# A change to a kernel

A Trainium2 kernel in raw Bass. Each change is traced through the code before it is run; then its result is given, and at the end why.

## The inputs

From the reference program:

~~~python
kernel_name = 'mk_macaron_d1_jaxref_r4_d1dc18'
~~~

The reference program's inputs, by name, type and shape:

~~~text
L0_attn_x: float32 [16, 512, 256]
L0_attn_Wq: float32 [256, 256]
L0_attn_bq: float32 [256]
L0_attn_Wk: float32 [256, 256]
L0_attn_bk: float32 [256]
L0_attn_Wv: float32 [256, 256]
L0_attn_bv: float32 [256]
L0_attn_Wo: float32 [256, 256]
L0_attn_bo: float32 [256]
L0_ffn_sim_matrix: float32 [256, 16]
L0_ffn_gates: float32 [16]
L0_ffn_q_proj: float32 [16, 256, 64]
L0_ffn_k_proj: float32 [16, 256, 64]
L0_ffn_v_proj: float32 [16, 256, 64]
L0_ffn_o_proj: float32 [16, 64, 256]
~~~

## The kernel

This version passes the check below. Parts that the changes do not touch are left out, as marked.

~~~python
from contextlib import ExitStack
import concourse.bass as bass
from concourse import mybir
F32 = mybir.dt.float32
ALU = mybir.AluOpType
ACT = mybir.ActivationFunctionType
ds = bass.ds
P = 128
NB, T, D = 16, 512, 256
KC = D // P
TPB = T // P
TILES = NB * TPB
H, HD = 16, D // 16
HG = 4
GROUPS = H // HG
STEPS = NB * GROUPS
UNITS = HG * TPB
E, ED = 16, 64
QKV = 3 * ED
TOPK = 31
ROUNDS = (TOPK + 7) // 8
LAST = TOPK - 8 * (ROUNDS - 1) - 1
SLOTS = 16
RING = 8
TOP_LAG, EXP_LAG, OUT_LAG, CTX_LAG = 3, 4, 5, 6
LAG_B = 5
LAG_A = 5
RINGX = 12
CHUNKS = E // 2
CTXW = HG * (HD + 1)
BIG = 3.0e38
MASKED = -1.0e30
START = {"a": 3, "b": 0}
BANK = {
    "ctxT": (-1, 2), "x": (0, 1), "hT": (2, 1), "lg": (2, 2),
    "ch0": (6, 2), "ch1": (7, 1), "ch2": (7, 2), "ch3": (8, 1), "ch4": (8, 2), "ch5": (9, 1), "ch6": (9, 2),
    "ch7": (10, 1), "qkT": (11, 1), "sc": (11, 2), "pT": (15, 1), "pv": (15, 2), "mixT0": (16, 1),
    "mixT1": (16, 2), "y": (17, 1), "xn": (18, 2),
}
ONLY_A, ONLY_B = ("ctxT", "x"), ("xn",)
def fill(job, key, t, last=False):
    keys = [k for k in BANK if k not in (ONLY_B if job == "a" else ONLY_A)]
    def time(k):
        return 2 * BANK[k][0] + BANK[k][1]
    own = keys.index(key)
    after = 0 if last else sum(time(k) + 2 * SLOTS < time(key) for k in keys)
    still = 0 if isinstance(t, int) and t == 0 else sum(time(k) - 2 * SLOTS > time(key) for k in keys)
    return t * len(keys) + (own + after - still)
def fills(job):
    return TILES * (len(BANK) - len(ONLY_B if job == "a" else ONLY_A))
def build(nc, x, wqk, bqk, wv, bv, wo, bo, sim, gates, wf, wof, out):
    with ExitStack() as ctx:
        def sb(name, *shape):
            return ctx.enter_context(nc.sbuf_tensor(name, list(shape), F32))
        def bank(name):
            return ctx.enter_context(nc.psum_tensor(name, [P, 512], F32))
        def sem(name):
            return ctx.enter_context(nc.semaphore(name))
        ident = sb("ident", P, P)
# ... lines 60 to 62 left out
        minus_one = sb("minus_one", P, E)
# ... lines 64 to 80 left out
        QT = sb("QT", P, T)
        KT = sb("KT", P, T)
        VT = sb("VT", HG * HD, T)
        V1 = sb("V1", P, TPB, HG, 2 * HD)
        cT = sb("cT", P, P)
        S = sb("S", P, RING, T)
        W = sb("W", P, 2, T)
        M8 = sb("M8", P, RING, 8 * ROUNDS)
        NM = sb("NM", P, RING, 1)
        MK = sb("MK", P, T)
        EX = sb("EX", P, 2, T)
        PR = sb("PR", P, 4, T)
        PTs = sb("PTs", P, 2, T)
        ctxr = sb("ctxr", P, 2, GROUPS, TPB * CTXW)
        x1r = sb("x1r", P, RINGX * D)
        crec = sb("crec", P, GROUPS, HG)
        ctxn = sb("ctxn", P, GROUPS, HG, HD)
        ctxT = sb("ctxT", P, KC, P)
# ... lines 99 to 146 left out
        jobs = {n: Job(n) for n in "ab"}
        for n, J in jobs.items():
# ... lines 149 to 164 left out
        xn = sb("xn", P, D)
        pS = [bank("pS0"), bank("pS1")]
        pT = [bank("pT0"), bank("pT1")]
        pO = bank("pO")
        pG = bank("pG")
# ... lines 170 to 182 left out
        s_kp, s_ke = sem("s_kp"), sem("s_ke")
        s_vt, s_vte = sem("s_vt"), sem("s_vte")
        s_vp, s_ve = sem("s_vp"), sem("s_ve")
        s_sc = sem("s_sc")
        s_ev = sem("s_ev")
        s_tk = sem("s_tk")
        s_nm = sem("s_nm")
        s_ex = sem("s_ex")
        s_ge = sem("s_ge")
        s_pr = sem("s_pr")
        s_prd = sem("s_prd")
        s_pt = sem("s_pt")
        s_pe = sem("s_pe")
        s_pv = sem("s_pv")
        s_oc = sem("s_oc")
        s_ot = sem("s_ot")
        s_o = sem("s_o")
        PASSES = 2 * ROUNDS - 1
        TH = 8 * (ROUNDS - 1) + LAST
        block = ctx.enter_context(nc.Block())
        def wait(eng, s, v):
            if not isinstance(v, int) or v > 0:
                eng.wait_ge(s, v)
        def held(eng, *counts):
            for s, v in counts:
                wait(eng, s, v)
            eng.sem_inc(s_passed[eng.engine], 1)
        def emit(eng, step):
            none = (None, None)
            step(eng, None, False, False, none, (0, None), None)
            with eng.Fori(1, LAG_B - 1) as t:
                step(eng, None, False, False, none, (t, t - 1), None)
            step(eng, None, False, False, none, (LAG_B - 1, LAG_B - 2), 0)
            step(eng, 0, True, False, none, (LAG_B, LAG_B - 1), 1)
            with eng.Fori(1, LAG_A) as s:
                step(eng, s, True, True, none, (s + LAG_B, s + LAG_B - 1), s + 1)
            s = LAG_A
            step(eng, s, True, True, (0, None), (s + LAG_B, s + LAG_B - 1), s + 1)
            with eng.Fori(LAG_A + 1, STEPS - LAG_B) as s:
                step(eng, s, True, True, (s - LAG_A, s - LAG_A - 1), (s + LAG_B, s + LAG_B - 1), s + 1)
            s = STEPS - LAG_B
            step(eng, s, True, True, (s - LAG_A, s - LAG_A - 1), (None, TILES - 1), s + 1)
            with eng.Fori(STEPS - LAG_B + 1, STEPS) as s:
                step(eng, s, True, True, (s - LAG_A, s - LAG_A - 1), none, s + 1)
            step(eng, STEPS, False, True, (STEPS - LAG_A, STEPS - LAG_A - 1), none, None)
            with eng.Fori(STEPS + 1 - LAG_A, TILES) as t:
                step(eng, None, False, False, (t, t - 1), none, None)
            step(eng, None, False, False, (None, TILES - 1), none, None)
        def both(a, b, j):
            out = []
            for n, (t, before) in (("a", a), ("b", b)):
                if before is not None:
                    out.append((jobs[n], before, j - START[n] + SLOTS, t is None))
                if t is not None:
                    out.append((jobs[n], t, j - START[n], False))
            return out
        def masked(eng, s, l):
            if l < 0:
                s, l = s - 1, l + UNITS
            if isinstance(s, int) and s < 0:
                return
            if l % HG == HG - 1:
                wait(eng, s_prd, s * TPB + (l // HG + 1))
            else:
                wait(eng, s_pr, s * (UNITS - TPB) + (l // HG * (HG - 1) + l % HG + 1))
        def lagged(s, j, lag, attn, prev):
            if (j >= lag and not attn) or (j < lag and not prev):
                return None
            return s * UNITS + (j - lag)
        x_t = x.rearrange("b (n p) d -> (b n) p d", p=P)
        out_t = out.rearrange("b (n p) d -> (b n) p d", p=P)
        LOADS = 6
        @block.sync
        def _(sp):
# ... lines 257 to 263 left out
            def step(sp, s, attn, prev, a, b, nx):
                if nx is not None:
                    wait(sp, s_ke, nx)
                    wait(sp, s_vte, nx)
                    sp.dma_start(wqk_cur[:], wqk[ds(nx % GROUPS, 1)].rearrange("a p c m -> p (a c) m")
                                 ).then_inc(s_w, 16)
                    sp.dma_start(wv_cur[:], wv[ds(nx % GROUPS, 1)].rearrange("a p c m -> p (a c) m")
                                 ).then_inc(s_w, 16)
                    sp.dma_start(bv_cur[:], bv[ds(nx % GROUPS, 1)].rearrange("a p c -> p (a c)")
                                 ).then_inc(s_w, 16)
                    sp.dma_start(bqk_cur[:], bqk[ds(nx % GROUPS, 1)].rearrange("a p c -> p (a c)")
                                 ).then_inc(s_w, 16)
                    wait(sp, s_vt, nx)
                    nb = nx // GROUPS
                    last = isinstance(s, int) and s >= STEPS - LAG_B or (
                        s is not None and not isinstance(s, int) and s.min_val >= STEPS - LAG_B)
                    sp.wait_ge(jobs["b"].sem["read"],
                               fills("b") if last else fill("b", "xn", nb * TPB + TPB - 1) + 1)
                    sp.dma_start(xnT[:], xnT_all[:, ds((nb % 2) * KC * T, KC * T)]
                                 .rearrange("p (c t) -> p c t", c=KC)).then_inc(s_xc, 16)
                t, before = b
                if t is not None:
                    J = jobs["b"]
                    if before is not None:
                        sp.wait_ge(J.sem["full"], fill("b", "y", before) + 1)
                    sp.dma_start(J.x[:, ds((t + 1) % 2 * D, D)], x_t[ds((t + 1) % TILES, 1)]
                                 .rearrange("a p d -> (a p) d")).then_inc(J.sem["x_in"], 16)
                t, before = a
                if before is not None:
                    J = jobs["a"]
                    sp.wait_ge(J.sem["read"], fill("a", "y", before, t is None) + 1)
                    sp.dma_start(out_t[ds(before, 1)].rearrange("a p d -> (a p) d"), y[:]
                                 ).then_inc(J.sem["out_st"], 16)
# ... lines 297 to 300 left out
        def _(pe):
# ... lines 302 to 313 left out
            def x_add(F, two, src, t, ring):
                return nc.tensor.matmul(F[:, 0:D], (ident2 if two else ident)[:], src[:, ds((t % ring) * D, D)],
                                        start=False, stop=True)
            def ffn(J, t, r, part, last):
                q = J.sem
                F = J.F
# ... lines 320 to 386 left out
            def step(pe, s, attn, prev, a, b, nx):
                for j in range(SLOTS):
                    qt, hh = divmod(j, HG)
                    if attn:
                        u = s * UNITS + j
                        if j == 0:
                            pe.wait_ge(s_ke, s + 1)
                        wait(pe, s_ev, u - 1)
                        r0 = 32 * hh
                        nc.tensor.matmul(pS[j % 2][:], QT[r0:r0 + HD, qt * P:(qt + 1) * P], KT[r0:r0 + HD, :],
# ... lines 397 to 400 left out
                    if u is not None:
                        lj = (j - OUT_LAG) % SLOTS
                        masked(pe, s, j - OUT_LAG)
                        wait(pe, s_pe, u - 1)
                        for c in range(TPB):
                            mm = nc.tensor.transpose(pT[lj % 2][:, c * P:(c + 1) * P],
                                                     PR[:, lj % 4, c * P:(c + 1) * P], ident[:])
                        mm.then_inc(s_pt, 1)
                    if lagged(s, j, CTX_LAG, attn, prev) is not None and (j - CTX_LAG) % HG == HG - 1:
                        lq = (j - CTX_LAG) % SLOTS // HG
                        n = (s if j >= CTX_LAG else s - 1) * TPB + lq
                        pe.wait_ge(s_oc, n + 1)
                        wait(pe, s_o, n)
                        if lq == 2:
                            pe.wait_ge(s_ke, s + 1)
                        elif attn:
                            pe.wait_ge(s_ve, s + 1)
                        nc.tensor.transpose(pG[:, 0:P], cT[:], ident[:]).then_inc(s_ot, 1)
                    for J, t, r, last in both(a, b, j):
                        ffn(J, t, r, 2, last)
                    if attn and j == 4:
                        held(pe, (s_vte, s + 1))
                        w = HG * HD
                        for n in range(TPB):
                            mm = nc.tensor.transpose(pG[:, n * w:(n + 1) * w], VT[:, n * P:(n + 1) * P],
                                                     ident[0:w, 0:w])
                        mm.then_inc(s_vp, 1)
                    if u is not None:
                        lq, lh = divmod(lj, HG)
                        if lj == 0:
                            pe.wait_ge(s_ve, s + 1)
                        if lh == 0:
                            wait(pe, s_oc, (s if j >= OUT_LAG else s - 1) * TPB + lq)
                        pe.wait_ge(s_pe, u + 1)
                        for c in range(TPB):
                            mm = nc.tensor.matmul(pO[32 * lh:32 * lh + 32, 0:P], V1[:, c, lh, :],
                                                  PTs[:, lj % 2, c * P:(c + 1) * P],
                                                  start=c == 0, stop=c == TPB - 1)
                        mm.then_inc(s_pv, 1)
                    if attn and j == 3:
                        pe.wait_ge(s_ke, s + 1)
                        wait(pe, s_o, s * TPB - 1)
                        for c in range(KC):
                            mm = nc.tensor.matmul(pG[0:HG * HD, :], wv_cur[:, c, :], xnT[:, c, :],
                                                  start=c == 0, stop=c == KC - 1)
                        mm.then_inc(s_vt, 1)
                    if nx is not None and j == 14:
                        pe.wait_ge(s_w, 64 * (nx + 1))
                        pe.wait_ge(s_xc, 16 * (nx + 1))
                        if attn:
                            pe.wait_ge(s_o, s * TPB + 2)
                        for c in range(KC):
                            mm = nc.tensor.matmul(pG[:, :], wqk_cur[:, c, :], xnT[:, c, :], start=c == 0,
                                                  stop=c == KC - 1)
# ... lines 455 to 463 left out
        def _(act):
# ... lines 465 to 468 left out
            def ffn(J, t, r, part, last):
                q = J.sem
                F = J.F
                x_now = J.x[:, ds((t % 2) * D, D)]
                if J.n == "b" and (r, part) == (0, 1):
                    held(act, (q["x_in"], (t + 1) * 16))
                    nc.scalar.activation(J.junk[:], x_now, ACT.Copy, accum_out=J.sm[:]).then_inc(q["x_sum"], 1)
                if (r, part) == (0, 2):
                    held(act, (q["x_mean"], t + 1))
                    nc.scalar.activation(J.junk[:], x_now, ACT.Square, bias=J.mn[:], accum_out=J.vs[:]
                                         ).then_inc(q["x_sq"], 1)
                if (r, part) == (1, 2):
                    held(act, (q["x_bias"], t + 1))
                    nc.scalar.activation(J.h[:], x_now, ACT.Identity, scale=J.rstd[:], bias=J.nmr[:]
                                         ).then_inc(q["h_norm"], 1)
                    act.wait_ge(q["h_norm"], t + 1)
                    nc.scalar.activation(J.junk[:], J.h[:], ACT.Square, accum_out=J.ss[:]).then_inc(q["h_sq"], 1)
                if (r, part) == (5, 2):
                    act.wait_ge(q["gate"], 7 * t + 7)
                    nc.scalar.activation(J.eg[:], J.RL[:], ACT.Exp, bias=J.nv[:]).then_inc(q["gate_exp"], 1)
                if (r, part) == (6, 1):
                    act.wait_ge(q["gate_em"], t + 1)
                    nc.scalar.activation(J.junk[:, 0:E], J.em[:], ACT.Copy, accum_out=J.gs[:]
                                         ).then_inc(q["gate_sum"], 1)
                if (r, part) == (14, 2):
                    act.wait_ge(q["sc_nmax"], t + 1)
                    nc.scalar.activation(J.Pf[:], J.Sr[:], ACT.Exp, bias=J.nm[:], scale=ED ** -0.5,
                                         accum_out=J.rs[:]).then_inc(q["sc_exp"], 1)
                if J.n == "b" and (r, part) == (17, 2):
                    held(act, (q["y_mean"], t + 1))
                    nc.scalar.activation(J.junk[:], x1r[:, ds((t % RINGX) * D, D)], ACT.Square, bias=mny[:],
                                         accum_out=vsy[:]).then_inc(q["y_sq"], 1)
                if J.n == "b" and (r, part) == (18, 1):
                    held(act, (q["y_bias"], t + 1))
                    nc.scalar.activation(xn[:], x1r[:, ds((t % RINGX) * D, D)], ACT.Identity, scale=rstdx[:],
                                         bias=nmrx[:]).then_inc(q["xn_norm"], 1)
                key = [k for k in BANK if BANK[k] == (r, part) and k not in (ONLY_B if J.n == "a" else ONLY_A)]
                if not key:
# ... lines 507 to 556 left out
            def step(act, s, attn, prev, a, b, nx):
                for j in range(SLOTS):
                    if attn:
                        u = s * UNITS + j
                        act.wait_ge(s_sc, u + 1)
                        masked(act, s, j - RING)
                        nc.scalar.copy(S[:, j % RING, :], pS[j % 2][:]).then_inc(s_ev, 1)
                    u = lagged(s, j, EXP_LAG, attn, prev)
                    if u is not None:
                        lj = (j - EXP_LAG) % SLOTS
                        act.wait_ge(s_nm, u + 1)
                        masked(act, s, j - EXP_LAG - 2)
                        nc.scalar.activation(EX[:, lj % 2, :], S[:, lj % RING, :], ACT.Exp, bias=NM[:, lj % RING, :],
                                             scale=HD ** -0.5).then_inc(s_ex, 1)
                    for J, t, r, last in both(a, b, j):
                        ffn(J, t, r, 1, last)
                    u = lagged(s, j, OUT_LAG, attn, prev)
                    if u is not None:
                        lj = (j - OUT_LAG) % SLOTS
                        act.wait_ge(s_pt, u + 1)
                        wait(act, s_pv, u - 1)
                        nc.scalar.copy(PTs[:, lj % 2, :], pT[lj % 2][:]).then_inc(s_pe, 1)
                    if lagged(s, j, CTX_LAG, attn, prev) is not None and (j - CTX_LAG) % HG == HG - 1:
                        lq = (j - CTX_LAG) % SLOTS // HG
                        ls = s if j >= CTX_LAG else s - 1
                        if not isinstance(ls, int) and ls.min_val >= LAG_A or isinstance(ls, int) and ls >= LAG_A:
                            act.wait_ge(jobs["a"].sem["ctx_norm"], ls - LAG_A + 1)
                        act.wait_ge(s_ot, ls * TPB + lq + 1)
                        nc.scalar.copy(ctxr[:, ds((ls // GROUPS) % 2, 1), ds(ls % GROUPS, 1),
                                            lq * CTXW:(lq + 1) * CTXW].rearrange("p a g (h e) -> p (a g h) e", h=HG),
                                       pG[:, 0:P].rearrange("p (h e) -> p h e", h=HG)[:, :, 0:HD + 1]
                                       ).then_inc(s_o, 1)
                    for J, t, r, last in both(a, b, j):
                        ffn(J, t, r, 2, last)
                    if u is not None and lj % HG == HG - 1:
                        n = (s if j >= OUT_LAG else s - 1) * TPB + lj // HG
                        act.wait_ge(s_pv, u + 1)
                        wait(act, s_ot, n)
                        nc.scalar.copy(cT[:], pO[:, 0:P]).then_inc(s_oc, 1)
                    if attn and j == 3:
                        act.wait_ge(s_vt, s + 1)
                        nc.scalar.activation(VT[:], pG[0:HG * HD, :], ACT.Identity, bias=bv_cur[:]).then_inc(s_vte, 1)
                    if attn and j == 4:
                        act.wait_ge(s_vp, s + 1)
                        wait(act, s_pv, s * UNITS)
                        nc.scalar.copy(V1[:, :, :, 0:HD],
                                       pG[:, 0:D].rearrange("p (n h d) -> p n h d", n=TPB, h=HG)).then_inc(s_ve, 1)
                    if nx is not None and j == 15:
                        act.wait_ge(s_qp, nx + 1)
                        if attn:
                            act.wait_ge(s_sc, (s + 1) * UNITS)
                        nc.scalar.activation(QT[:], pG[:], ACT.Identity, bias=bqk_cur[:, 0:1]).then_inc(s_qe, 1)
                        act.wait_ge(s_kp, nx + 1)
                        nc.scalar.activation(KT[:], pG[:], ACT.Identity, bias=bqk_cur[:, 1:2]).then_inc(s_ke, 1)
            emit(act, step)
        @block.vector
        def _(dve):
# ... lines 614 to 616 left out
            for n in "ab":
                J = jobs[n]
# ... lines 619 to 635 left out
            nc.vector.memset(M8[:], 0.0).then_inc(s_ini, 1)
            dve.wait_ge(s_ini, 4)
            dve.wait_ge(s_cst, 3)
            nc.vector.memset(M8[:], 0.0).then_inc(s_const, 1)
            dve.wait_ge(s_sig, 1)
            def ffn(J, t, r, last):
                q = J.sem
                if r == 4:
                    wait(dve, q["read"], fill(J.n, "lg", t) + 1)
                    nc.vector.tensor_tensor(J.L[:], J.Lr[:], sig[:], ALU.subtract).then_inc(q["lg"], 1)
                    held(dve, (q["lg"], t + 1))
                    nc.vector.max(J.v8[:], J.L[:]).then_inc(q["lg_top"], 1)
                    dve.wait_ge(q["lg_top"], t + 1)
                    nc.vector.tensor_copy(J.mr8[:, 0:2], J.v8[:, 0:2]).then_inc(q["lg_pair"], 1)
                    held(dve, (q["lg_pair"], t + 1))
                    nc.vector.match_replace(J.R[:], J.mr8[:], J.L[:], -BIG).then_inc(q["lg_repl"], 1)
                if r == 13:
                    held(dve, (q["read"], fill(J.n, "sc", t) + 1))
                    nc.vector.reduce_max(J.mxr[:], J.Sr[:], axis=mybir.AxisListType.X).then_inc(q["sc_max"], 1)
            def keep(s, j, attn, prev):
                v = lagged(s, j, EXP_LAG, attn, prev)
                l = (j - EXP_LAG) % SLOTS
                if v is None or l % HG != HG - 1:
                    return
                dve.wait_ge(s_ex, v + 1)
                wait(dve, s_pt, v - 3)
                nc.vector.scalar_tensor_tensor(
                    out=PR[:, l % 4, :], in0=S[:, l % RING, :], scalar=M8[:, l % RING, TH:TH + 1],
                    in1=EX[:, l % 2, :], op0=ALU.is_ge, op1=ALU.mult).then_inc(s_prd, 1)
            def step(dve, s, attn, prev, a, b, nx):
                for j in range(SLOTS):
                    u = lagged(s, j, TOP_LAG, attn, prev)
                    if u is not None and j % 2 == 1:
                        done = u * PASSES
                        src = [S[:, (j - TOP_LAG + i) % RING, :] for i in range(2)]
                        for k in range(PASSES):
                            if k == 4:
                                keep(s, j, attn, prev)
                            for i in range(2):
                                m = M8[:, (j - TOP_LAG + i) % RING, k // 2 * 8:k // 2 * 8 + 8]
                                if k == 0:
                                    held(dve, (s_ev, u + i + 1))
                                else:
                                    held(dve, (s_tk, done + 2 * k + i - 1))
                                if k % 2 == 0:
                                    nc.vector.max(m, src[i]).then_inc(s_tk, 1)
                                else:
                                    to = W[:, i, :]
                                    nc.vector.match_replace(to, m, src[i], -BIG).then_inc(s_tk, 1)
                                    src[i] = to
                    elif u is None and prev and j < EXP_LAG:
                        dve.wait_ge(s_tk, s * UNITS * PASSES)
                        keep(s, j, attn, prev)
                    for J, t, r, last in both(a, b, j):
                        ffn(J, t, r, last)
            emit(dve, step)
        @block.gpsimd
        def _(pool):
            nc.gpsimd.memset(ident[:], 0.0).then_inc(s_cst, 1)
            nc.gpsimd.memset(ones[:], 1.0)
            nc.gpsimd.memset(minus_half[:], -0.5)
# ... lines 697 to 708 left out
            def rstd(src, v1, v2, op1, op2, guarded, out, src_ready, guard_ready, out_ready, t):
                held(pool, (src_ready, t + 1))
                ops = (op1,) if op2 is None else (op1, op2)
                nc.gpsimd.tensor_scalar(guarded[:], src[:], v1, v2, *ops).then_inc(guard_ready, 1)
                pool.wait_ge(guard_ready, t + 1)
                nc.gpsimd.tensor_tensor(out[:], guarded[:], minus_half[:, 0:1], ALU.pow).then_inc(out_ready, 1)
            def ffn(J, t, r, last):
                q = J.sem
                if J.n == "a" and r == -2:
                    held(pool, (s_o, (t // TPB) * (GROUPS * TPB) + GROUPS * TPB))
                    c = ctxr[:, ds((t // TPB) % 2, 1), :, ds((t % TPB) * CTXW, CTXW)].rearrange(
                        "p a g (h e) -> p (a g) h e", h=HG)
                    nc.gpsimd.tensor_tensor(crec[:], c[:, :, :, HD],
                                            minus_one[:].rearrange("p (g h) -> p g h", g=GROUPS), ALU.pow
                                            ).then_inc(q["ctx_rec"], 1)
                    held(pool, (q["ctx_rec"], t + 1))
                    nc.gpsimd.tensor_tensor(ctxn[:], c[:, :, :, 0:HD],
                                            crec[:].unsqueeze(3).broadcast_to([P, GROUPS, HG, HD]),
                                            ALU.mult).then_inc(q["ctx_norm"], 1)
                if r == 0:
                    held(pool, (q["x_sum"], t + 1) if J.n == "b" else (q["read"], fill("a", "x", t) + 1))
# ... lines 730 to 749 left out
                if r == 6:
                    pool.wait_ge(q["gate"], 7 * t + 7)
                    pool.wait_ge(q["gate_exp"], t + 1)
                    nc.gpsimd.tensor_tensor(J.em[:], J.eg[:], J.mk[:], ALU.mult).then_inc(q["gate_em"], 1)
                    pool.wait_ge(q["gate_sum"], t + 1)
                    pool.wait_ge(q["gate_sum"], t + 1)
                    nc.gpsimd.tensor_tensor(J.rgs[:], J.gs[:], minus_one[:, 0:1], ALU.pow).then_inc(q["gate_rec"], 1)
                    held(pool, (q["gate_rec"], t + 1))
                    nc.gpsimd.tensor_scalar(J.rw[:], J.em[:], J.rgs[:], None, ALU.mult).then_inc(q["rw"], 1)
                if r in (8, 9, 10):
                    k = r - 7
                    pool.wait_ge(q["read"], fill(J.n, f"ch{2 * k + 1}", t) + 1)
                    if k > 1:
                        pool.wait_ge(q["qkv_add"], 4 * t + k - 1)
                    nc.gpsimd.tensor_tensor(J.MX[:, 0:4, :], J.MX[:, 0:4, :], J.MX[:, 4 * k:4 * k + 4, :], ALU.add
                                            ).then_inc(q["qkv_add"], 1)
                if r == 10:
                    pool.wait_ge(q["qkv_add"], 4 * t + 3)
                    nc.gpsimd.tensor_tensor(J.MX[:, 0:2, :], J.MX[:, 0:2, :], J.MX[:, 2:4, :], ALU.add
                                            ).then_inc(q["qkv_add"], 1)
# ... lines 770 to 772 left out
                    nc.gpsimd.tensor_tensor(J.vall[:, ds(t % TPB, 1), :].rearrange("p a d -> p (a d)"),
                                            J.MX[:, 0, 2 * ED:QKV], J.MX[:, 1, 2 * ED:QKV], ALU.add
                                            ).then_inc(q["v_ready"], 1)
                if r == 14:
                    held(pool, (q["sc_max"], t + 1))
                    nc.gpsimd.tensor_scalar(J.nm[:], J.mxr[:], -ED ** -0.5, None, ALU.mult).then_inc(q["sc_nmax"], 1)
                if r == 15:
                    pool.wait_ge(q["sc_exp"], t + 1)
                    nc.gpsimd.tensor_tensor(J.rrs[:], J.rs[:], minus_one[:, 0:1], ALU.pow).then_inc(q["sc_rec"], 1)
                    held(pool, (q["sc_rec"], t + 1))
                    nc.gpsimd.tensor_scalar(J.rwn[:], J.rw[:], J.rrs[:], None, ALU.mult).then_inc(q["rw_sum"], 1)
                    pool.wait_ge(q["read"], fill(J.n, "pv", t, last) + 1)
                    pool.wait_ge(q["rw_sum"], t + 1)
                    nc.gpsimd.tensor_tensor(J.mix[:], J.att[:].unsqueeze(1).broadcast_to([P, E, ED]),
                                            J.rwn[:].unsqueeze(2).broadcast_to([P, E, ED]), ALU.mult
                                            ).then_inc(q["mix"], 1)
                if J.n == "b" and r == 17:
                    held(pool, (q["read"], fill("b", "y", t, last) + 1))
                    nc.gpsimd.tensor_scalar(mny[:], smy[:], -1.0 / D, None, ALU.mult).then_inc(q["y_mean"], 1)
                    rstd(vsy, 1.0 / D, 1e-5, ALU.mult, ALU.add, vex, rstdx, q["y_sq"], q["y_eps"], q["y_rstd"], t)
                    held(pool, (q["y_rstd"], t + 1))
                    nc.gpsimd.tensor_scalar(nmrx[:], mny[:], rstdx[:], None, ALU.mult).then_inc(q["y_bias"], 1)
            def step(pool, s, attn, prev, a, b, nx):
                for j in range(SLOTS):
                    u = lagged(s, j, OUT_LAG, attn, prev)
                    lj = (j - OUT_LAG) % SLOTS
                    if u is not None and lj % HG < HG - 1:
                        n = (s if j >= OUT_LAG else s - 1) * (UNITS - TPB) + (lj // HG * (HG - 1) + lj % HG)
                        held(pool, (s_pr, n), (s_tk, u * PASSES + (2 * PASSES - 1 if lj % 2 == 0 else PASSES)))
                        nc.gpsimd.tensor_scalar(MK[:], S[:, lj % RING, :], M8[:, lj % RING, TH:TH + 1], None,
                                                ALU.is_ge).then_inc(s_ge, 1)
                        pool.wait_ge(s_ge, n + 1)
                        pool.wait_ge(s_ex, u + 1)
                        wait(pool, s_pt, u - 3)
                        nc.gpsimd.tensor_tensor(PR[:, lj % 4, :], MK[:], EX[:, lj % 2, :], ALU.mult
                                                ).then_inc(s_pr, 1)
                    u = lagged(s, j, EXP_LAG, attn, prev)
                    if u is not None:
                        lj = (j - EXP_LAG) % SLOTS
                        held(pool, (s_tk, u * PASSES + 1 if lj % 2 == 0 else u * PASSES - PASSES + 2))
                        nc.gpsimd.tensor_scalar(NM[:, lj % RING, :], M8[:, lj % RING, 0:1], -HD ** -0.5, None,
                                                ALU.mult).then_inc(s_nm, 1)
                    for J, t, r, last in both(a, b, j):
                        ffn(J, t, r, last)
            emit(pool, step)
def kernel(**inputs):
# ... lines 819 to 826 left out
    def by_chunk(w):
        return w.reshape(-1, P, w.shape[-1]).transpose(1, 0, 2)
# ... lines 829 to 845 left out
    args = [nc.dram_tensor(f"in_{k}", a.shape, mybir.dt.from_np(a.dtype), kind="ExternalInput").ap()
            for k, a in arrays.items()]
    out = nc.dram_tensor("out_y", (NB, T, D), F32, kind="ExternalOutput").ap()
# ... lines 849 to 852 left out
~~~

## The check

Each version is built for the chip and then run in the instruction-level simulator with its race detector on. The run must end, and the outputs must be finite and agree with the reference within bounds. A version can fail by a data race, a semaphore race, a deadlock, NaN or inf, wrong values, a read of memory that it has not written, or a refusal by the build. The simulator fills memory that was never written with NaN and refuses most reads of bytes that still belong to an earlier tile.

## Change 1, to the kernel above

~~~diff
--- before.py
+++ after.py
@@ -22,20 +22,21 @@
 LAST = TOPK - 8 * (ROUNDS - 1) - 1
 SLOTS = 16
 RING = 8
-TOP_LAG, EXP_LAG, OUT_LAG, CTX_LAG = 3, 4, 5, 6
+TOP_LAG, EXP_LAG, MASK_LAG, OUT_LAG, PV_LAG, CTX_LAG = 3, 4, 5, 6, 7, 8
+RINGE = 4
 LAG_B = 5
 LAG_A = 5
-RINGX = 12
+RINGX = 10
 CHUNKS = E // 2
 CTXW = HG * (HD + 1)
 BIG = 3.0e38
 MASKED = -1.0e30
 START = {"a": 3, "b": 0}
 BANK = {
-    "ctxT": (-1, 2), "x": (0, 1), "hT": (2, 1), "lg": (2, 2),
-    "ch0": (6, 2), "ch1": (7, 1), "ch2": (7, 2), "ch3": (8, 1), "ch4": (8, 2), "ch5": (9, 1), "ch6": (9, 2),
-    "ch7": (10, 1), "qkT": (11, 1), "sc": (11, 2), "pT": (15, 1), "pv": (15, 2), "mixT0": (16, 1),
-    "mixT1": (16, 2), "y": (17, 1), "xn": (18, 2),
+    "ctxT": (-1, 2), "x": (0, 1), "hT": (2, 2), "lg": (3, 1),
+    "ch0": (8, 1), "ch1": (8, 2), "ch2": (9, 1), "ch3": (9, 2), "ch4": (10, 1), "ch5": (10, 2), "ch6": (11, 1),
+    "ch7": (11, 2), "qkT": (13, 1), "sc": (13, 2), "pT": (16, 2), "pv": (17, 1), "mixT0": (18, 1),
+    "mixT1": (18, 2), "y": (19, 1), "xn": (21, 2),
 }
 ONLY_A, ONLY_B = ("ctxT", "x"), ("xn",)
 def fill(job, key, t, last=False):
@@ -88,8 +89,7 @@
         M8 = sb("M8", P, RING, 8 * ROUNDS)
         NM = sb("NM", P, RING, 1)
         MK = sb("MK", P, T)
-        EX = sb("EX", P, 2, T)
-        PR = sb("PR", P, 4, T)
+        EX = sb("EX", P, RINGE, T)
         PTs = sb("PTs", P, 2, T)
         ctxr = sb("ctxr", P, 2, GROUPS, TPB * CTXW)
         x1r = sb("x1r", P, RINGX * D)
@@ -404,42 +404,39 @@
                         wait(pe, s_pe, u - 1)
                         for c in range(TPB):
                             mm = nc.tensor.transpose(pT[lj % 2][:, c * P:(c + 1) * P],
-                                                     PR[:, lj % 4, c * P:(c + 1) * P], ident[:])
+                                                     EX[:, lj % RINGE, c * P:(c + 1) * P], ident[:])
                         mm.then_inc(s_pt, 1)
                     if lagged(s, j, CTX_LAG, attn, prev) is not None and (j - CTX_LAG) % HG == HG - 1:
                         lq = (j - CTX_LAG) % SLOTS // HG
                         n = (s if j >= CTX_LAG else s - 1) * TPB + lq
                         pe.wait_ge(s_oc, n + 1)
                         wait(pe, s_o, n)
-                        if lq == 2:
-                            pe.wait_ge(s_ke, s + 1)
-                        elif attn:
-                            pe.wait_ge(s_ve, s + 1)
-                        nc.tensor.transpose(pG[:, 0:P], cT[:], ident[:]).then_inc(s_ot, 1)
+                        nc.tensor.transpose(pO[:, P:2 * P], cT[:], ident[:]).then_inc(s_ot, 1)
                     for J, t, r, last in both(a, b, j):
                         ffn(J, t, r, 2, last)
-                    if attn and j == 4:
+                    if attn and j == 6:
                         held(pe, (s_vte, s + 1))
                         w = HG * HD
                         for n in range(TPB):
                             mm = nc.tensor.transpose(pG[:, n * w:(n + 1) * w], VT[:, n * P:(n + 1) * P],
                                                      ident[0:w, 0:w])
                         mm.then_inc(s_vp, 1)
+                    u = lagged(s, j, PV_LAG, attn, prev)
                     if u is not None:
+                        lj = (j - PV_LAG) % SLOTS
                         lq, lh = divmod(lj, HG)
                         if lj == 0:
                             pe.wait_ge(s_ve, s + 1)
                         if lh == 0:
-                            wait(pe, s_oc, (s if j >= OUT_LAG else s - 1) * TPB + lq)
+                            wait(pe, s_oc, (s if j >= PV_LAG else s - 1) * TPB + lq)
                         pe.wait_ge(s_pe, u + 1)
                         for c in range(TPB):
                             mm = nc.tensor.matmul(pO[32 * lh:32 * lh + 32, 0:P], V1[:, c, lh, :],
                                                   PTs[:, lj % 2, c * P:(c + 1) * P],
                                                   start=c == 0, stop=c == TPB - 1)
                         mm.then_inc(s_pv, 1)
-                    if attn and j == 3:
+                    if attn and j == 4:
                         pe.wait_ge(s_ke, s + 1)
-                        wait(pe, s_o, s * TPB - 1)
                         for c in range(KC):
                             mm = nc.tensor.matmul(pG[0:HG * HD, :], wv_cur[:, c, :], xnT[:, c, :],
                                                   start=c == 0, stop=c == KC - 1)
@@ -448,7 +445,7 @@
                         pe.wait_ge(s_w, 64 * (nx + 1))
                         pe.wait_ge(s_xc, 16 * (nx + 1))
                         if attn:
-                            pe.wait_ge(s_o, s * TPB + 2)
+                            pe.wait_ge(s_ve, s + 1)
                         for c in range(KC):
                             mm = nc.tensor.matmul(pG[:, :], wqk_cur[:, c, :], xnT[:, c, :], start=c == 0,
                                                   stop=c == KC - 1)
@@ -473,32 +470,32 @@
                 if J.n == "b" and (r, part) == (0, 1):
                     held(act, (q["x_in"], (t + 1) * 16))
                     nc.scalar.activation(J.junk[:], x_now, ACT.Copy, accum_out=J.sm[:]).then_inc(q["x_sum"], 1)
-                if (r, part) == (0, 2):
+                if (r, part) == (1, 1):
                     held(act, (q["x_mean"], t + 1))
                     nc.scalar.activation(J.junk[:], x_now, ACT.Square, bias=J.mn[:], accum_out=J.vs[:]
                                          ).then_inc(q["x_sq"], 1)
-                if (r, part) == (1, 2):
+                if (r, part) == (2, 1):
                     held(act, (q["x_bias"], t + 1))
                     nc.scalar.activation(J.h[:], x_now, ACT.Identity, scale=J.rstd[:], bias=J.nmr[:]
                                          ).then_inc(q["h_norm"], 1)
                     act.wait_ge(q["h_norm"], t + 1)
                     nc.scalar.activation(J.junk[:], J.h[:], ACT.Square, accum_out=J.ss[:]).then_inc(q["h_sq"], 1)
-                if (r, part) == (5, 2):
+                if (r, part) == (6, 1):
                     act.wait_ge(q["gate"], 7 * t + 7)
                     nc.scalar.activation(J.eg[:], J.RL[:], ACT.Exp, bias=J.nv[:]).then_inc(q["gate_exp"], 1)
-                if (r, part) == (6, 1):
+                if (r, part) == (7, 1):
                     act.wait_ge(q["gate_em"], t + 1)
                     nc.scalar.activation(J.junk[:, 0:E], J.em[:], ACT.Copy, accum_out=J.gs[:]
                                          ).then_inc(q["gate_sum"], 1)
-                if (r, part) == (14, 2):
+                if (r, part) == (16, 1):
                     act.wait_ge(q["sc_nmax"], t + 1)
                     nc.scalar.activation(J.Pf[:], J.Sr[:], ACT.Exp, bias=J.nm[:], scale=ED ** -0.5,
                                          accum_out=J.rs[:]).then_inc(q["sc_exp"], 1)
-                if J.n == "b" and (r, part) == (17, 2):
+                if J.n == "b" and (r, part) == (20, 1):
                     held(act, (q["y_mean"], t + 1))
                     nc.scalar.activation(J.junk[:], x1r[:, ds((t % RINGX) * D, D)], ACT.Square, bias=mny[:],
                                          accum_out=vsy[:]).then_inc(q["y_sq"], 1)
-                if J.n == "b" and (r, part) == (18, 1):
+                if J.n == "b" and (r, part) == (21, 1):
                     held(act, (q["y_bias"], t + 1))
                     nc.scalar.activation(xn[:], x1r[:, ds((t % RINGX) * D, D)], ACT.Identity, scale=rstdx[:],
                                          bias=nmrx[:]).then_inc(q["xn_norm"], 1)
@@ -564,10 +561,10 @@
                     u = lagged(s, j, EXP_LAG, attn, prev)
                     if u is not None:
                         lj = (j - EXP_LAG) % SLOTS
-                        act.wait_ge(s_nm, u + 1)
-                        masked(act, s, j - EXP_LAG - 2)
-                        nc.scalar.activation(EX[:, lj % 2, :], S[:, lj % RING, :], ACT.Exp, bias=NM[:, lj % RING, :],
-                                             scale=HD ** -0.5).then_inc(s_ex, 1)
+                        act.wait_ge(s_nm, (s if j >= EXP_LAG else s - 1) * (UNITS // 2) + (lj // 2 + 1))
+                        wait(act, s_pt, u - (RINGE - 1))
+                        nc.scalar.activation(EX[:, lj % RINGE, :], S[:, lj % RING, :], ACT.Exp,
+                                             bias=NM[:, lj % RING, :], scale=HD ** -0.5).then_inc(s_ex, 1)
                     for J, t, r, last in both(a, b, j):
                         ffn(J, t, r, 1, last)
                     u = lagged(s, j, OUT_LAG, attn, prev)
@@ -584,19 +581,21 @@
                         act.wait_ge(s_ot, ls * TPB + lq + 1)
                         nc.scalar.copy(ctxr[:, ds((ls // GROUPS) % 2, 1), ds(ls % GROUPS, 1),
                                             lq * CTXW:(lq + 1) * CTXW].rearrange("p a g (h e) -> p (a g h) e", h=HG),
-                                       pG[:, 0:P].rearrange("p (h e) -> p h e", h=HG)[:, :, 0:HD + 1]
+                                       pO[:, P:2 * P].rearrange("p (h e) -> p h e", h=HG)[:, :, 0:HD + 1]
                                        ).then_inc(s_o, 1)
                     for J, t, r, last in both(a, b, j):
                         ffn(J, t, r, 2, last)
+                    u = lagged(s, j, PV_LAG, attn, prev)
+                    lj = (j - PV_LAG) % SLOTS
                     if u is not None and lj % HG == HG - 1:
-                        n = (s if j >= OUT_LAG else s - 1) * TPB + lj // HG
+                        n = (s if j >= PV_LAG else s - 1) * TPB + lj // HG
                         act.wait_ge(s_pv, u + 1)
                         wait(act, s_ot, n)
                         nc.scalar.copy(cT[:], pO[:, 0:P]).then_inc(s_oc, 1)
-                    if attn and j == 3:
+                    if attn and j == 4:
                         act.wait_ge(s_vt, s + 1)
                         nc.scalar.activation(VT[:], pG[0:HG * HD, :], ACT.Identity, bias=bv_cur[:]).then_inc(s_vte, 1)
-                    if attn and j == 4:
+                    if attn and j == 6:
                         act.wait_ge(s_vp, s + 1)
                         wait(act, s_pv, s * UNITS)
                         nc.scalar.copy(V1[:, :, :, 0:HD],
@@ -640,6 +639,11 @@
             dve.wait_ge(s_sig, 1)
             def ffn(J, t, r, last):
                 q = J.sem
+                if J.n == "a" and r == -3:
+                    held(dve, (s_o, (t // TPB) * (GROUPS * TPB) + GROUPS * TPB))
+                    nc.vector.reciprocal(crec[:], ctxr[:, ds((t // TPB) % 2, 1), :, ds((t % TPB) * CTXW, CTXW)]
+                                         .rearrange("p a g (h e) -> p (a g) h e", h=HG)[:, :, :, HD]
+                                         ).then_inc(q["ctx_rec"], 1)
                 if r == 4:
                     wait(dve, q["read"], fill(J.n, "lg", t) + 1)
                     nc.vector.tensor_tensor(J.L[:], J.Lr[:], sig[:], ALU.subtract).then_inc(q["lg"], 1)
@@ -649,30 +653,36 @@
                     nc.vector.tensor_copy(J.mr8[:, 0:2], J.v8[:, 0:2]).then_inc(q["lg_pair"], 1)
                     held(dve, (q["lg_pair"], t + 1))
                     nc.vector.match_replace(J.R[:], J.mr8[:], J.L[:], -BIG).then_inc(q["lg_repl"], 1)
-                if r == 13:
+                if r == 14:
                     held(dve, (q["read"], fill(J.n, "sc", t) + 1))
                     nc.vector.reduce_max(J.mxr[:], J.Sr[:], axis=mybir.AxisListType.X).then_inc(q["sc_max"], 1)
             def keep(s, j, attn, prev):
-                v = lagged(s, j, EXP_LAG, attn, prev)
-                l = (j - EXP_LAG) % SLOTS
+                v = lagged(s, j, MASK_LAG + 1, attn, prev)
+                l = (j - MASK_LAG - 1) % SLOTS
                 if v is None or l % HG != HG - 1:
                     return
                 dve.wait_ge(s_ex, v + 1)
-                wait(dve, s_pt, v - 3)
                 nc.vector.scalar_tensor_tensor(
-                    out=PR[:, l % 4, :], in0=S[:, l % RING, :], scalar=M8[:, l % RING, TH:TH + 1],
-                    in1=EX[:, l % 2, :], op0=ALU.is_ge, op1=ALU.mult).then_inc(s_prd, 1)
+                    out=EX[:, l % RINGE, :], in0=S[:, l % RING, :], scalar=M8[:, l % RING, TH:TH + 1],
+                    in1=EX[:, l % RINGE, :], op0=ALU.is_ge, op1=ALU.mult).then_inc(s_prd, 1)
             def step(dve, s, attn, prev, a, b, nx):
                 for j in range(SLOTS):
                     u = lagged(s, j, TOP_LAG, attn, prev)
+                    if j % 2 == 1:
+                        if u is None and prev and j < MASK_LAG + 1:
+                            dve.wait_ge(s_tk, s * UNITS * PASSES)
+                        keep(s, j, attn, prev)
                     if u is not None and j % 2 == 1:
                         done = u * PASSES
-                        src = [S[:, (j - TOP_LAG + i) % RING, :] for i in range(2)]
+                        r0 = (j - TOP_LAG) % RING
+                        src = [S[:, r0 + i, :] for i in range(2)]
                         for k in range(PASSES):
-                            if k == 4:
-                                keep(s, j, attn, prev)
+                            if k == 2:
+                                dve.wait_ge(s_tk, done + 2)
+                                nc.vector.tensor_scalar(NM[:, r0:r0 + 2, 0], M8[:, r0:r0 + 2, 0], -HD ** -0.5, None,
+                                                        ALU.mult).then_inc(s_nm, 1)
                             for i in range(2):
-                                m = M8[:, (j - TOP_LAG + i) % RING, k // 2 * 8:k // 2 * 8 + 8]
+                                m = M8[:, r0 + i, k // 2 * 8:k // 2 * 8 + 8]
                                 if k == 0:
                                     held(dve, (s_ev, u + i + 1))
                                 else:
@@ -683,9 +693,6 @@
                                     to = W[:, i, :]
                                     nc.vector.match_replace(to, m, src[i], -BIG).then_inc(s_tk, 1)
                                     src[i] = to
-                    elif u is None and prev and j < EXP_LAG:
-                        dve.wait_ge(s_tk, s * UNITS * PASSES)
-                        keep(s, j, attn, prev)
                     for J, t, r, last in both(a, b, j):
                         ffn(J, t, r, last)
             emit(dve, step)
@@ -715,13 +722,9 @@
             def ffn(J, t, r, last):
                 q = J.sem
                 if J.n == "a" and r == -2:
-                    held(pool, (s_o, (t // TPB) * (GROUPS * TPB) + GROUPS * TPB))
+                    held(pool, (q["ctx_rec"], t + 1))
                     c = ctxr[:, ds((t // TPB) % 2, 1), :, ds((t % TPB) * CTXW, CTXW)].rearrange(
                         "p a g (h e) -> p (a g) h e", h=HG)
-                    nc.gpsimd.tensor_tensor(crec[:], c[:, :, :, HD],
-                                            minus_one[:].rearrange("p (g h) -> p g h", g=GROUPS), ALU.pow
-                                            ).then_inc(q["ctx_rec"], 1)
-                    held(pool, (q["ctx_rec"], t + 1))
                     nc.gpsimd.tensor_tensor(ctxn[:], c[:, :, :, 0:HD],
                                             crec[:].unsqueeze(3).broadcast_to([P, GROUPS, HG, HD]),
                                             ALU.mult).then_inc(q["ctx_norm"], 1)
@@ -751,19 +754,19 @@
                     pool.wait_ge(q["gate"], 7 * t + 7)
                     pool.wait_ge(q["gate_exp"], t + 1)
                     nc.gpsimd.tensor_tensor(J.em[:], J.eg[:], J.mk[:], ALU.mult).then_inc(q["gate_em"], 1)
-                    pool.wait_ge(q["gate_sum"], t + 1)
+                if r == 7:
                     pool.wait_ge(q["gate_sum"], t + 1)
                     nc.gpsimd.tensor_tensor(J.rgs[:], J.gs[:], minus_one[:, 0:1], ALU.pow).then_inc(q["gate_rec"], 1)
                     held(pool, (q["gate_rec"], t + 1))
                     nc.gpsimd.tensor_scalar(J.rw[:], J.em[:], J.rgs[:], None, ALU.mult).then_inc(q["rw"], 1)
-                if r in (8, 9, 10):
-                    k = r - 7
+                if r in (10, 11, 12):
+                    k = r - 9
                     pool.wait_ge(q["read"], fill(J.n, f"ch{2 * k + 1}", t) + 1)
                     if k > 1:
                         pool.wait_ge(q["qkv_add"], 4 * t + k - 1)
                     nc.gpsimd.tensor_tensor(J.MX[:, 0:4, :], J.MX[:, 0:4, :], J.MX[:, 4 * k:4 * k + 4, :], ALU.add
                                             ).then_inc(q["qkv_add"], 1)
-                if r == 10:
+                if r == 12:
                     pool.wait_ge(q["qkv_add"], 4 * t + 3)
                     nc.gpsimd.tensor_tensor(J.MX[:, 0:2, :], J.MX[:, 0:2, :], J.MX[:, 2:4, :], ALU.add
                                             ).then_inc(q["qkv_add"], 1)
@@ -773,45 +776,40 @@
                     nc.gpsimd.tensor_tensor(J.vall[:, ds(t % TPB, 1), :].rearrange("p a d -> p (a d)"),
                                             J.MX[:, 0, 2 * ED:QKV], J.MX[:, 1, 2 * ED:QKV], ALU.add
                                             ).then_inc(q["v_ready"], 1)
-                if r == 14:
+                if r == 15:
                     held(pool, (q["sc_max"], t + 1))
                     nc.gpsimd.tensor_scalar(J.nm[:], J.mxr[:], -ED ** -0.5, None, ALU.mult).then_inc(q["sc_nmax"], 1)
-                if r == 15:
+                if r == 16:
                     pool.wait_ge(q["sc_exp"], t + 1)
                     nc.gpsimd.tensor_tensor(J.rrs[:], J.rs[:], minus_one[:, 0:1], ALU.pow).then_inc(q["sc_rec"], 1)
                     held(pool, (q["sc_rec"], t + 1))
                     nc.gpsimd.tensor_scalar(J.rwn[:], J.rw[:], J.rrs[:], None, ALU.mult).then_inc(q["rw_sum"], 1)
+                if r == 17:
                     pool.wait_ge(q["read"], fill(J.n, "pv", t, last) + 1)
                     pool.wait_ge(q["rw_sum"], t + 1)
                     nc.gpsimd.tensor_tensor(J.mix[:], J.att[:].unsqueeze(1).broadcast_to([P, E, ED]),
                                             J.rwn[:].unsqueeze(2).broadcast_to([P, E, ED]), ALU.mult
                                             ).then_inc(q["mix"], 1)
-                if J.n == "b" and r == 17:
+                if J.n == "b" and r == 19:
                     held(pool, (q["read"], fill("b", "y", t, last) + 1))
                     nc.gpsimd.tensor_scalar(mny[:], smy[:], -1.0 / D, None, ALU.mult).then_inc(q["y_mean"], 1)
+                if J.n == "b" and r == 20:
                     rstd(vsy, 1.0 / D, 1e-5, ALU.mult, ALU.add, vex, rstdx, q["y_sq"], q["y_eps"], q["y_rstd"], t)
                     held(pool, (q["y_rstd"], t + 1))
                     nc.gpsimd.tensor_scalar(nmrx[:], mny[:], rstdx[:], None, ALU.mult).then_inc(q["y_bias"], 1)
             def step(pool, s, attn, prev, a, b, nx):
                 for j in range(SLOTS):
-                    u = lagged(s, j, OUT_LAG, attn, prev)
-                    lj = (j - OUT_LAG) % SLOTS
+                    u = lagged(s, j, MASK_LAG, attn, prev)
+                    lj = (j - MASK_LAG) % SLOTS
                     if u is not None and lj % HG < HG - 1:
-                        n = (s if j >= OUT_LAG else s - 1) * (UNITS - TPB) + (lj // HG * (HG - 1) + lj % HG)
+                        n = (s if j >= MASK_LAG else s - 1) * (UNITS - TPB) + (lj // HG * (HG - 1) + lj % HG)
                         held(pool, (s_pr, n), (s_tk, u * PASSES + (2 * PASSES - 1 if lj % 2 == 0 else PASSES)))
                         nc.gpsimd.tensor_scalar(MK[:], S[:, lj % RING, :], M8[:, lj % RING, TH:TH + 1], None,
                                                 ALU.is_ge).then_inc(s_ge, 1)
                         pool.wait_ge(s_ge, n + 1)
                         pool.wait_ge(s_ex, u + 1)
-                        wait(pool, s_pt, u - 3)
-                        nc.gpsimd.tensor_tensor(PR[:, lj % 4, :], MK[:], EX[:, lj % 2, :], ALU.mult
+                        nc.gpsimd.tensor_tensor(EX[:, lj % RINGE, :], MK[:], EX[:, lj % RINGE, :], ALU.mult
                                                 ).then_inc(s_pr, 1)
-                    u = lagged(s, j, EXP_LAG, attn, prev)
-                    if u is not None:
-                        lj = (j - EXP_LAG) % SLOTS
-                        held(pool, (s_tk, u * PASSES + 1 if lj % 2 == 0 else u * PASSES - PASSES + 2))
-                        nc.gpsimd.tensor_scalar(NM[:, lj % RING, :], M8[:, lj % RING, 0:1], -HD ** -0.5, None,
-                                                ALU.mult).then_inc(s_nm, 1)
                     for J, t, r, last in both(a, b, j):
                         ffn(J, t, r, last)
             emit(pool, step)
~~~

### Trace

1. Hunks in order.
 - Constants: lags become TOP 3, EXP 4, MASK 5, OUT 6, PV 7, CTX 8. `RINGE` is 4, `RINGX` goes from 12 to 10, and the `BANK` times move.
 - Buffers: `PR` goes, and `EX` has four slots.
 - PE: transposes read `EX`. The context transpose writes `pO[:, P:2 * P]` instead of `pG`. V work moves to slots 4 and 6, and PV to lag 7. The slot 14 wait is on `s_ve`.
 - ACT: the ffn keys shift, exp waits on `s_nm` per pair and on `s_pt`, and the context copy reads `pO[:, P:2*P]`.
 - DVE: it takes over `crec` and `NM`. `keep` writes `EX` in place.
 - Pool: masking is in place at lag 5, the `NM` and `crec` code is removed, and ffn rounds move.

2. `fill` with the new times. For job a, `y` is time 39, so keys below 7 count as after: `ctxT` 0, `x` 1, `hT` 6. `lg` is 7, which is the same slot and part, and `both` yields the earlier tile first. For `lg`, 39 - 32 > 7 is false. Both sides agree. For job b, `xn` is 44, so `hT` 6 and `lg` 7 count. `pT` in job a is 34, so `ctxT` and `x` count, and `x` is issued in part 1 before `pT` in part 2. The counts are consistent.

3. Does `keep` fall on odd slots? Lag 6 with `l % 4 == 3` gives j = 9, 13, 1, 5, all odd. Unit 3 finishes top-k in slot 5, and slot 7 waits on later `s_tk` values before slot 9 runs. In the final step, j = 5 first waits `s_tk, s * UNITS * PASSES`. `s_ex` for unit 3 comes from ACT slot 7. The threshold and the exp are both covered.

4. `NM`. At slot 3, `r0` = 0, and after `dve.wait_ge(s_tk, done + 2)` both first maxima are complete. At slot 9, `r0` = 6 and the slice 6:8 stays in the ring. Exp for units 0 and 1 waits for 1, and for units 2 and 3 for 2. A later step adds 8, which equals `UNITS // 2`. Can unit 8 overwrite `NM` before the exp of unit 0 reads it? `s_ev` for unit 8 follows `masked(act, s, 0)`, whose multiply waited on `s_ex`. It cannot.

5. `EX` ring. Exp for unit 4 waits `s_pt >= 1`, so unit 0 has been transposed, and that transpose waited on its mask. Unit 0 is transposed in PE slot 6, while ACT writes unit 4 in slot 8. Pool orders `MK` by `s_pr` and `s_ge`, and its in-place multiply follows `s_ex`. `S` slot reuse still waits on the mask, which follows both top-k and exp. No fault.

6. `crec`. Job a starts at slot 3, so r = -3 is slot 0. Tile 0 waits `s_o >= 16`, whose last increment is in step 4 slot 7, while the read is in step 5. `reciprocal` takes an SBUF view `[P, 4, 4]` and matching `crec`. Could tile 1 overwrite `crec` while Pool multiplies tile 0? DVE waited at r = 4 for the `lg` of tile 0. That result depends on `ctxT` and so on `ctxn`; the PE lines in between are left out. `ctxr` reuse waits on `ctx_norm`, which follows `ctx_rec`.

7. `pG`. V at slot 4 waits `s_ke`. V transposes at slot 6 hold for `s_vte`. The V1 copy waits `s_vp` and `s_pv >= s*16`, and unit 15 of the previous step is PE slot 6, after the V transposes. PV unit 0 in slot 7 waits `s_ve`. Slot 14 waits `s_ve`. The removed `s_o` waits protected context reads of `pG`, which no longer exist. There is neither a cycle nor an overlap.

8. `pO`, with `cT` first. The copy of `pO[:, 0:P]` in ACT slot 10 waits `s_pv >= 4`. PE slot 11 then waits `s_oc >= 1` and `s_o >= 0`, and transposes into `pO[:, 128:256]`. ACT cannot be reading the left half then. The column ranges are disjoint and each PV group closes inside its slot, so clearing written-bits loses no partial sum.

9. Does anything hold the next PV behind the ACT read of the right half? In the same PE slot 11, lag 7 gives lj = 4, lq = 1, lh = 0. Its waits are `s_oc >= 1`, already met, and `s_pe >= 5`. Unit 4 is copied to `PTs` in ACT slot 10. The context copy is in ACT slot 11, after `s_ot >= 1`, and raises `s_o`. The next PE wait on `s_o` is before the following transpose, four slots later. So these two accesses are unordered by the printed waits:
 - PE: `nc.tensor.matmul(pO[32 * lh:32 * lh + 32, 0:P], ...)`, partitions 0 to 31.
 - ACT: `pO[:, P:2 * P].rearrange(...)`, partitions 0 to 127.

10. Other trips. Slot 15 has lj = 8, needing `s_pe >= 9` from ACT slot 14, and its context read is in ACT slot 15. Slot 3 has lj = 12 of the previous step, with the same shape. Slot 7 has lj = 0 and waits `s_ve` from ACT slot 6, still before the read in slot 7. The PE part 2 ffn between them is left out; the ACT part 2 ffn stands after the context copy, so a PE wait on it would order the pair, and none is printed.

11. Weight of that overlap. Both touch one 2 KiB bank in the same quadrant. The Trainium skill's PSUM page says a TensorE write and a ScalarE read in one bank and quadrant collide even at disjoint columns, and asks for guarding by bank. The bytes themselves never overlap, so a check by bytes alone would not see it.

12. Ring and ffn rounds. In step s, job b writes `x1r` tile s+4 and job a's `x` reads tile s-5. The displaced tile is s-6, read a step earlier. The write lines are left out. Chunk adds at r 10, 11, 12 follow `ch3`, `ch5`, `ch7` at 9, 10, 11 part 2. `qkT` at 13 follows. `y_mean` at 19, `y_sq` at 20, Pool `rstd` at 20 and `xn_norm` at 21 run forward. Pool r = 0 may wait on ACT's r = 0 work, which depends on nothing later in Pool's visible order. SBUF shrinks.

13. Weighing. Counts, rings and the removed waits hold as printed. The one open fault is step 9: PE resumes PV in `pO` immediately after `s_ot`, the moment ACT begins reading that bank. It recurs four times per step and is first met in slot 11 of step 0. The forecast is a PSUM bank conflict, with the reservation that the columns are disjoint.

Verdict before the run: it fails with a data race (chance of passing: 45 in 100).

### Result

The version failed with a data race.

~~~text
PsumBankConflict: PSUM bank conflict (core 0): PE WRITE(pO) and the earlier Activation READ(pO) both use PSUM bank 6, partitions 0-31, and nothing orders them: the earlier instruction is Activation instruction #241 and engine PE is only synchronized with Activation instructions through #239.
Prior Instruction I-4057 : ACT TensorCopy wait:S[s_ot]>=1 out=[dt.float32@ctxr_set:[[2176, 128], [1, 68]]] in=[dt.float32@pO_set+128:[[512, 128], [32, 4], [1, 17]]]  update:S[s_o]++1
Current Instruction I-819 :  PE Matmult wait:S[s_pe]>=5 out=[dt.float32@pO_set:[[512, 32], [1, 128]]] in=[dt.float32@PTs_set:[[1024, 128], [1, 128]], dt.float32@V1_set:[[512, 128], [1, 32]]] start_tensor_calc=True stop_tensor_calc=False tile_size=(128, 32) tile_position=(0, 0) 
~~~

## Why change 1 failed

Another version passed the same check. Against the failing version:

~~~diff
--- before.py
+++ after.py
@@ -387,6 +387,11 @@
             def step(pe, s, attn, prev, a, b, nx):
                 for j in range(SLOTS):
                     qt, hh = divmod(j, HG)
+                    if lagged(s, j, CTX_LAG, attn, prev) is not None and (j - CTX_LAG) % HG == HG - 1:
+                        lq = (j - CTX_LAG) % SLOTS // HG
+                        n = (s if j >= CTX_LAG else s - 1) * TPB + lq
+                        pe.wait_ge(s_oc, n + 1)
+                        nc.tensor.transpose(pO[:, P:2 * P], cT[:], ident[:]).then_inc(s_ot, 1)
                     if attn:
                         u = s * UNITS + j
                         if j == 0:
@@ -406,12 +411,6 @@
                             mm = nc.tensor.transpose(pT[lj % 2][:, c * P:(c + 1) * P],
                                                      EX[:, lj % RINGE, c * P:(c + 1) * P], ident[:])
                         mm.then_inc(s_pt, 1)
-                    if lagged(s, j, CTX_LAG, attn, prev) is not None and (j - CTX_LAG) % HG == HG - 1:
-                        lq = (j - CTX_LAG) % SLOTS // HG
-                        n = (s if j >= CTX_LAG else s - 1) * TPB + lq
-                        pe.wait_ge(s_oc, n + 1)
-                        wait(pe, s_o, n)
-                        nc.tensor.transpose(pO[:, P:2 * P], cT[:], ident[:]).then_inc(s_ot, 1)
                     for J, t, r, last in both(a, b, j):
                         ffn(J, t, r, 2, last)
                     if attn and j == 6:
@@ -428,7 +427,7 @@
                         if lj == 0:
                             pe.wait_ge(s_ve, s + 1)
                         if lh == 0:
-                            wait(pe, s_oc, (s if j >= PV_LAG else s - 1) * TPB + lq)
+                            wait(pe, s_o, (s if j >= PV_LAG else s - 1) * TPB + lq)
                         pe.wait_ge(s_pe, u + 1)
                         for c in range(TPB):
                             mm = nc.tensor.matmul(pO[32 * lh:32 * lh + 32, 0:P], V1[:, c, lh, :],
@@ -565,14 +564,6 @@
                         wait(act, s_pt, u - (RINGE - 1))
                         nc.scalar.activation(EX[:, lj % RINGE, :], S[:, lj % RING, :], ACT.Exp,
                                              bias=NM[:, lj % RING, :], scale=HD ** -0.5).then_inc(s_ex, 1)
-                    for J, t, r, last in both(a, b, j):
-                        ffn(J, t, r, 1, last)
-                    u = lagged(s, j, OUT_LAG, attn, prev)
-                    if u is not None:
-                        lj = (j - OUT_LAG) % SLOTS
-                        act.wait_ge(s_pt, u + 1)
-                        wait(act, s_pv, u - 1)
-                        nc.scalar.copy(PTs[:, lj % 2, :], pT[lj % 2][:]).then_inc(s_pe, 1)
                     if lagged(s, j, CTX_LAG, attn, prev) is not None and (j - CTX_LAG) % HG == HG - 1:
                         lq = (j - CTX_LAG) % SLOTS // HG
                         ls = s if j >= CTX_LAG else s - 1
@@ -584,13 +575,20 @@
                                        pO[:, P:2 * P].rearrange("p (h e) -> p h e", h=HG)[:, :, 0:HD + 1]
                                        ).then_inc(s_o, 1)
                     for J, t, r, last in both(a, b, j):
+                        ffn(J, t, r, 1, last)
+                    u = lagged(s, j, OUT_LAG, attn, prev)
+                    if u is not None:
+                        lj = (j - OUT_LAG) % SLOTS
+                        act.wait_ge(s_pt, u + 1)
+                        wait(act, s_pv, u - 1)
+                        nc.scalar.copy(PTs[:, lj % 2, :], pT[lj % 2][:]).then_inc(s_pe, 1)
+                    for J, t, r, last in both(a, b, j):
                         ffn(J, t, r, 2, last)
                     u = lagged(s, j, PV_LAG, attn, prev)
                     lj = (j - PV_LAG) % SLOTS
                     if u is not None and lj % HG == HG - 1:
                         n = (s if j >= PV_LAG else s - 1) * TPB + lj // HG
                         act.wait_ge(s_pv, u + 1)
-                        wait(act, s_ot, n)
                         nc.scalar.copy(cT[:], pO[:, 0:P]).then_inc(s_oc, 1)
                     if attn and j == 4:
                         act.wait_ge(s_vt, s + 1)
~~~

The PE context transpose now lands in `pO[:, P:2 * P]`, and ACT reads it there for `ctxr`. The PV matmuls still write `pO[..., 0:P]`, in the same bank.

In step 0, slot 11, PE transposes and raises `s_ot` to 1. PV unit 4 (lq 1, lh 0) then waits only for `s_oc >= 1`, already met, and `s_pe >= 5`, raised by ACT's slot 10 copy. ACT's context copy waits `s_ot >= 1` and comes after that slot 10 copy, so neither wait covers it. It raises `s_o`, which PE does not await before the matmul. The message names this pair: `s_pe>=5` against the read at `pO_set+128`, bank 6, partitions 0-31.

In the passing kernel the context result used `pG`, whose later writers waited on `s_o`. PV's `s_oc` wait protected the only use of `pO` inside the steps.

The repair changes PV's lh 0 wait to `s_o` with the same count, so PV follows the context read. That is a cure. Moving the transpose and context copy earlier gets `s_o` raised sooner; the dropped `s_o` and `s_ot` waits are implied by the new one.

The deciding rule, in the message and in the Trainium skill's PSUM page, goes by bank and quadrant, so disjoint columns do not help. By that page a chip is harmed if the two overlap: `PSUM_COLLISION` and mostly wrong read data (not run).

The trace in hindsight. The forecast was right. Step 9 decided it, with the very pair and count of the message: `s_pe >= 5`, partitions 0 to 31. Recounted: the `fill` times in step 2, slots 9, 13, 1, 5 in step 3, `s_o >= 16` reached in step 4 slot 7 in step 6, and PV lj 4, 8, 12, 0 at slots 11, 15, 3, 7 in steps 9 and 10.

The result settles two doubts: the unprinted PE ffn between transpose and PV does not order the pair in step 0 slot 11 (steps 9 and 10), and the check does go by bank (step 11). Steps 6 and 12 rested partly on left-out lines, for the reuse of `crec` and `x1r`; the repair leaves those lines alone and passes the simulator.

To carry over. When a result is moved into free columns of a PSUM bank that already has another producer, check that the next TensorE write to any column of that bank and quadrant is ordered after the reader's completion, not just after the older consumer's.
